# A change to a kernel

A Trainium2 kernel in Tile for eight cores. Each change is traced through the code before it is run; then its result is given, and at the end why.

## The inputs

From the reference program:

~~~python
kernel_name = 'mk_seq_postln_d2_jaxref_r8_070d94'
~~~

The reference program's inputs, by name, type and shape, before any split over the cores:

~~~text
L0_attn_x: bfloat16 [1, 2048, 128]
L0_attn_Wq: bfloat16 [128, 1024]
L0_attn_Wk: bfloat16 [128, 1024]
L0_attn_Wv: bfloat16 [128, 1024]
L0_attn_Wo: bfloat16 [1024, 128]
L0_attn_bo: bfloat16 [128]
L0_ffn_W1: bfloat16 [512, 128]
L0_ffn_b1: bfloat16 [512]
L0_ffn_W2: bfloat16 [128, 512]
L0_ffn_b2: bfloat16 [128]
L1_attn_qkv_w: bfloat16 [192, 128]
L1_attn_qkv_alpha: bfloat16 [192, 1]
L1_attn_bias_q: bfloat16 [1, 16, 1, 1]
L1_attn_bias_k: bfloat16 [1, 16, 1, 1]
L1_attn_q_alpha: bfloat16 [1, 16, 1, 1]
L1_attn_q_zp: bfloat16 [1, 16, 1, 1]
L1_attn_k_alpha: bfloat16 [1, 16, 1, 1]
L1_attn_k_zp: bfloat16 [1, 16, 1, 1]
L1_attn_v_alpha: bfloat16 [1, 16, 1, 1]
L1_attn_v_zp: bfloat16 [1, 16, 1, 1]
L1_attn_attn_alpha: bfloat16 [1, 16, 1, 1]
L1_attn_attn_zp: bfloat16 [1, 16, 1, 1]
L1_attn_proj_w: bfloat16 [128, 64]
L1_attn_proj_b: bfloat16 [128]
L1_attn_proj_alpha: bfloat16 [128, 1]
L1_ffn_Wg: bfloat16 [128, 16]
L1_ffn_bg: bfloat16 [16]
L1_ffn_W1: bfloat16 [16, 128, 512]
L1_ffn_b1: bfloat16 [16, 512]
L1_ffn_W2: bfloat16 [16, 512, 128]
L1_ffn_b2: bfloat16 [16, 128]
~~~

## The kernel

This version passes the check below. Parts that the changes do not touch are left out, as marked.

~~~python
import numpy as np
import ml_dtypes
from concourse import mybir
import concourse.bass as bass
BF = mybir.dt.bfloat16
F32 = mybir.dt.float32
F16 = mybir.dt.float16
A = mybir.AluOpType
ACTF = mybir.ActivationFunctionType
AX = mybir.AxisListType
NT = 16
MAG = 12582912.0
XS = 2.0 ** -20
QOFF = 1152.0
def input_shard_spec():
    return {}
def _tables():
# ... lines 18 to 23 left out
    before = np.broadcast_to((c[None, :] < c[:, None])[:, None, :], (8, 128, 8)).astype(np.float32)
# ... lines 25 to 30 left out
    hmask = (hd[:, None] // 4 == np.arange(16)[None, :]).astype(np.float32)
# ... lines 32 to 40 left out
def kernel(tc, ins, outs):
    nc = tc.nc
    out = outs[0]
    cmask_d, cf_d, cb_d, kidx_d, orow_d = [nc.inline_tensor(a, name=n) for a, n in zip(_tables(), ("tcmask", "tcf", "tcb", "tkidx", "torow"))]
    V, S, G, T, D = nc.vector, nc.scalar, nc.gpsimd, nc.tensor, nc.sync
    groups = [list(range(8))]
    pid = nc.scalar.partition_id()
    import contextlib
    es = contextlib.ExitStack()
    with es:
        cst = es.enter_context(tc.tile_pool(name="cst", bufs=1))
        wk = es.enter_context(tc.tile_pool(name="wk", bufs=2))
        es0 = es.enter_context(contextlib.ExitStack())
        c0p = es0.enter_context(tc.tile_pool(name="c0p", bufs=1))
        esw = es0.enter_context(contextlib.ExitStack())
        sqp = esw.enter_context(tc.tile_pool(name="sqp", bufs=1))
        w0 = esw.enter_context(tc.tile_pool(name="w0", bufs=2))
        es2 = es.enter_context(contextlib.ExitStack())
        ps = es2.enter_context(tc.tile_pool(name="ps", bufs=2, space=bass.MemoryType.PSUM))
        pacc = es2.enter_context(tc.tile_pool(name="pacc", bufs=1, space=bass.MemoryType.PSUM))
        def big(shape, dt=F32):
# ... lines 62 to 67 stand in the diff
        cf = cst.tile([128, 162], F32, name="cf")
        cmask = cst.tile([128, 1, 24], BF, name="cmask")
        xk = c0p.tile([128, NT, 128], BF, name="xk")
        wq = c0p.tile([128, 1024], BF, name="wq")
        wkk = c0p.tile([128, 1024], BF, name="wkk")
# ... lines 73 to 76 left out
        D.dma_start(out=cb[:, 0:128], in_=cb_d[:, 0:128])
        S.dma_start(out=xo[:], in_=xov[bass.ds(pid, 1)].rearrange("c p a d -> (c p) a d"))
        D.dma_start(out=wq[:, 0:256], in_=ins["L0_attn_Wq"][:, 0:256])
        D.dma_start(out=wkk[:, 0:256], in_=ins["L0_attn_Wk"][:, 0:256])
        D.dma_start(out=xk[:, 0:8, :], in_=xkv[:, 0:8, :])
        S.dma_start(out=cmask[:, 0, :], in_=cmask_d[bass.ds(pid, 1), :, :].rearrange("c p m -> (c p) m"))
        D.dma_start(out=wq[:, 256:1024], in_=ins["L0_attn_Wq"][:, 256:1024])
        D.dma_start(out=wkk[:, 256:1024], in_=ins["L0_attn_Wk"][:, 256:1024])
        D.dma_start(out=xk[:, 8:16, :], in_=xkv[:, 8:16, :])
        D.dma_start(out=cb[:, 128:512], in_=cb_d[:, 128:512])
        D.dma_start(out=wv[:], in_=ins["L0_attn_Wv"][:])
        D.dma_start(out=wo[:], in_=ins["L0_attn_Wo"].rearrange("(c p) o -> p c o", p=128))
        D.dma_start(out=cf[:], in_=cf_d[:])
        identb = cb[:, 0:128]
        onesb = cb[:, 128:256]
        preb = cb[:, 256:384]
        selb = cb[0:16, 384:512]
        hmask = cf[:, 128:144]
        iota16 = cf[:, 146:162]
# ... lines 96 to 101 left out
        D.dma_start(out=w1[:], in_=ins["L0_ffn_W1"].rearrange("(c p) d -> p c d", p=128))
        w2 = c0p.tile([128, 512], BF, name="w2")
        D.dma_start(out=w2[:], in_=ins["L0_ffn_W2"][:])
# ... lines 105 to 115 left out
        D.dma_start(out=pw[:], in_=ins["L1_attn_proj_w"][:])
        pal = cst.tile([128, 1], BF, name="pal")
        D.dma_start(out=pal[:], in_=ins["L1_attn_proj_alpha"][:])
# ... lines 119 to 123 left out
        D.dma_start(out=rows[0:64], in_=ins["L1_ffn_b1"].rearrange("e (c p) -> (e c) p", p=128))
        D.dma_start(out=rows[64:68], in_=ins["L0_ffn_b1"].rearrange("(c p) -> c p", p=128))
        pb = bcast_row("pb", ins["L1_attn_proj_b"][:], 128)
        wg = cst.tile([128, 16], BF, name="wg")
        D.dma_start(out=wg[:], in_=ins["L1_ffn_Wg"][:])
        bg = bcast_row("bg", ins["L1_ffn_bg"][:], 16)
        eb2 = cst.tile([16, 128], BF, name="eb2")
        D.dma_start(out=eb2[:], in_=ins["L1_ffn_b2"][:])
        ew1 = cst.tile([128, 16, 512], BF, name="ew1")
        ew2 = cst.tile([128, 16, 4, 128], BF, name="ew2")
# ... lines 134 to 137 left out
        tp = aux([128, 2, 128], BF)
# ... lines 139 to 180 left out
        tiny = cst.tile([128, 1], BF, name="tiny")
# ... lines 182 to 191 left out
        def proj2(g):
            pts = [aux([128, 2, 256]) for j in range(2)]
# ... lines 194 to 196 left out
            dst = qp[:, 4 * g:4 * g + 4, :].rearrange("p (i j) q -> p j i q", j=2)
# ... lines 198 to 232 left out
        def bh(hf):
            pts = [aux([128, 4, 128]) for j in range(2)]
# ... lines 235 to 238 left out
            dst = Bh[:, 8 * hf:8 * hf + 8, :].rearrange("p (i j) q -> p j i q", j=2)
# ... lines 240 to 255 left out
        def tern1():
# ... lines 257 to 261 left out
            for k in range(2):
                neg = w0.tile([128, 512], BF, tag="neg", name="neg", bufs=1)
                V.tensor_scalar(neg[:], wsrc(k), thr[:, 1, k:k + 1], None, A.is_lt)
                terns[k] = w0.tile([128, 512], BF, tag="tern", name="tern", bufs=2)
                V.scalar_tensor_tensor(terns[k][:], wsrc(k), thr[:, 0, k:k + 1], neg[:], A.is_gt, A.subtract)
        def tern2(k):
            tp = aux([128, 4, 128], BF)
            for i in range(4):
                T.transpose(tp[:, i, :], terns[k][:, 128 * i:128 * i + 128], identb)
            S.copy((w1T, w2T)[k][:], tp[:])
        def round_(dst, src, eng=V):
            eng.tensor_scalar(dst, src, MAG, None, A.add)
            eng.tensor_scalar(dst, dst, MAG, None, A.subtract)
        qalf = cst.tile([128, 3], F32, name="qalf")
        qri = cst.tile([128, 3], F32, name="qri")
        qwT = cst.tile([128, 3, 128], BF, name="qwT")
        qwi = cst.tile([128, 3, 128], BF, name="qwi")
        def qw1():
            V.tensor_copy(qalf[:], qal[:])
            V.reciprocal(qri[:], qalf[:])
            t0 = w0.tile([128, 3, 128], F32, tag="qw0", name="qw0", bufs=1)
            for s in range(3):
                V.tensor_scalar(t0[:, s], qw[:, s, :], qri[:, s:s + 1], 7.0, A.mult, A.min)
            V.tensor_scalar(t0[:], t0[:], -8.0, MAG, A.max, A.add)
            V.tensor_scalar(qwi[:], t0[:], MAG, None, A.subtract)
        def qw2():
            tp = aux([128, 3, 128], BF)
            for s in range(3):
# ... lines 290 to 297 stand in the diff
            t0 = w0.tile([128, 64], F32, tag="pw0", name="pw0", bufs=1)
# ... lines 299 to 311 stand in the diff
        aal = cst.tile([128, 16], BF, name="aal")
        ri = cst.tile([128, 10], F32, name="ri")
        zr = cst.tile([128, 10], F32, name="zr")
        cqk = cst.tile([128, 1], F32, name="cqk")
        vsc = cst.tile([128, 16], F32, name="vsc")
        azo = cst.tile([128, 16], F32, name="azo")
        qA = cst.tile([128, 2], F32, name="qA")
        qB = cst.tile([128, 2], F32, name="qB")
        qZ = cst.tile([128, 2], F32, name="qZ")
        vA = cst.tile([128, 1, 16, 4], F32, name="vA")
        vB = cst.tile([128, 16], F32, name="vB")
        b1f = cst.tile([128, 4], F32, name="b1f")
        eb1f = cst.tile([128, 16, 4], F32, name="eb1f")
        def prm1():
            pt = aux([128, 128])
            T.matmul(pt[:, 0:10], lhsT=selb, rhs=prm[:], start=True, stop=True)
            for i in range(4):
                T.matmul(pt[:, 32 + 16 * i:48 + 16 * i], lhsT=prm[:, 6 + i:7 + i].broadcast_to([16, 128]), rhs=cb[0:16, 0:16], start=True, stop=True)
            V.tensor_copy(pf[:], pt[:, 0:10])
            V.tensor_copy(hr[:].rearrange("p i h -> p (i h)"), pt[:, 32:96])
            tp = aux([128, 68], BF)
            T.transpose(tp[:], rows[:], identb[0:68, 0:68])
            V.tensor_copy(eb1f[:].rearrange("p e c -> p (e c)"), tp[:, 0:64])
            V.tensor_copy(b1f[:], tp[:, 64:68])
        safe1 = cst.tile([128, 1], F32, name="safe1")
        cqs = cst.tile([128, 1], F32, name="cqs")
# ... lines 338 to 345 left out
        def prm2():
# ... lines 347 to 364 left out
            V.scalar_tensor_tensor(lim[:, 2:3], lim[:, 2:3], 4.0, cqk[:], A.mult, A.mult)
            V.tensor_scalar(lim[:, 3:4], lim[:, 2:3], 60.0, None, A.is_lt)
            V.scalar_tensor_tensor(lim[:, 2:3], lim[:, 2:3], -60.0, lim[:, 3:4], A.is_gt, A.mult)
            V.scalar_tensor_tensor(lim[:, 3:4], pf[:, 8:9], 1e-6, lim[:, 2:3], A.is_gt, A.mult)
            V.scalar_tensor_tensor(lim[:, 4:5], pf[:, 8:9], 1e6, lim[:, 3:4], A.is_lt, A.mult)
            V.scalar_tensor_tensor(ok1[:], zr[:, 9:10], -128.5, lim[:, 4:5], A.is_gt, A.mult)
            flag(flag1, ok1[:], 127.5)
            pt = aux([128, 1])
            T.matmul(pt[:], lhsT=ok1[:].broadcast_to([128, 128]), rhs=ones1[:], start=True, stop=True)
            V.tensor_scalar(safe1[:], pt[:], 127.5, None, A.is_gt)
            V.tensor_tensor(cqs[:], safe1[:], cqk[:], A.mult)
            vr = wk.tile([128, 16], F32, tag="vr", name="vr", bufs=1)
            V.reciprocal(vr[:], hr[:, 0])
            V.tensor_tensor(vA[:, 0], qav[:].rearrange("p (h d) -> p h d", h=16), vr[:].unsqueeze(2).broadcast_to([128, 16, 4]), A.mult)
            round_(vB[:], hr[:, 1])
            V.tensor_scalar(vB[:], vB[:], QOFF, None, A.add)
        Wb = cst.tile([128, 8, 128], BF, name="Wb")
        def wb():
            G.tensor_tensor(Wb[:], identb.unsqueeze(1).broadcast_to([128, 8, 128]), cmask[:, 0, 16:24].unsqueeze(2).broadcast_to([128, 8, 128]), A.mult)
            G.tensor_tensor(Wb[:], Wb[:], preb.unsqueeze(1).broadcast_to([128, 8, 128]), A.add)
        nhalf = cst.tile([128, 2], F32, name="nhalf")
        G.memset(nhalf[:], -0.5)
        steps0 = [[[(0, 0)], [(1, 0), (7, 112)]], [[(2, 0), (6, 96)], [(3, 0), (5, 80)]], [[(4, 0)]]]
        steps1 = [[[(2 * i, 0)], [(2 * i + 1, 0)]] for i in range(4)] + [[[(t + 8, o) for t, o in sl] for sl in st] for st in steps0]
        UNITS = [(0, 0), (1, 0), (0, 1), (0, 2), (0, 3), (1, 1), (1, 2), (1, 3)]
        STEPS = [(a, g, i, st) for a, g in UNITS for i, st in enumerate((steps0, steps1)[a])]
# ... lines 391 to 396 stand in the diff
        def q0(a, t):
            return max(0, 16 * (t - 8 * a))
        def logits(n):
            a, g, i, st = STEPS[n]
            pt = big([128, 2, 4, 128])
            for j, sl in enumerate(st):
# ... lines 403 to 405 left out
            E = w0.tile([128, 2, 4, 128], BF, tag="E", name="E", bufs=8)
            Es[n] = E
            if len(st) == 2:
                S.activation(E[:], pt[:], ACTF.Exp)
            else:
                S.activation(E[:, 0, :, 0:64], pt[:, 0, :, 0:64], ACTF.Exp)
            if st[0][0][0] >= 8 * a:
                ns = len(st)
                G.tensor_tensor(E[:, 0:ns, :, 0:16], E[:, 0:ns, :, 0:16], cmask[:, :, 0:16].unsqueeze(1).broadcast_to([128, ns, 4, 16]), A.mult)
                for j, sl in enumerate(st):
                    for t, off in sl[1:]:
                        G.tensor_tensor(E[:, j, :, off:off + 16], E[:, j, :, off:off + 16], cmask[:, :, 0:16].broadcast_to([128, 4, 16]), A.mult)
        def esum(n):
            a, g, i, st = STEPS[n]
            u = UNITS.index((a, g))
            E = Es[n]
# ... lines 422 to 441 stand in the diff
            return fs
        def pv(n):
            a, g, i, st = STEPS[n]
            u = UNITS.index((a, g))
            if i == 0:
                ots[u] = pacc.tile([128, 4, 128], F32, name=f"ot{u % 2}")
            for j, sl in enumerate(st):
                for t, off in sl:
                    q = q0(a, t)
                    T.matmul(ots[u][:, :, q:128], lhsT=xk[:, t, :], rhs=Es[n][:, j, :, off:off + 128 - q], start=(t == 0), stop=(t == 4 + 8 * a))
        def gend0(u):
            otbs[u] = w0.tile([128, 4, 128], BF, tag="otb", name="otb", bufs=3)
# ... lines 454 to 465 stand in the diff
            yps[u] = aux([128, 4, 128])
            for h in range(4):
                T.matmul(yps[u][:, h, :], lhsT=otbs[u][:, h, :], rhs=Bh[:, 4 * UNITS[u][1] + h, :], start=True, stop=True)
# ... lines 469 to 476 stand in the diff
            V.bn_stats(st[:], src[:, a, :])
            V.bn_aggr(mv[:], st[:])
            ve = wk.tile([128, 1], F32, tag=f"ve{a}", name="ve")
            V.tensor_scalar(ve[:], mv[:, 1:2], 1e-5, None, A.add)
            rs = wk.tile([128, 1], F32, tag=f"rs{a}", name="rs")
            G.tensor_tensor(rs[:], ve[:], nhalf[:, 0:1], A.pow)
            return mv, rs
        def layernorm2(dst, src, a, mv, rs):
            V.tensor_scalar(dst[:, a, :], src[:, a, :], mv[:, 0:1], rs[:], A.subtract, A.mult)
# ... lines 486 to 492 stand in the diff
            return slice(128 * a, 128 * a + 128)
        x1 = cst.tile([128, 2, 128], F16, name="x1")
        x1t = cst.tile([128, 256], F16, name="x1t")
        x1b = cst.tile([128, 2, 128], F32, name="x1b")
        x2 = cst.tile([128, 2, 128], F16, name="x2")
        x2t = cst.tile([128, 256], F16, name="x2t")
        x2b = cst.tile([128, 2, 128], F32, name="x2b")
        ff = [cst.tile([128, 2, 256], F16, name=f"ff{i}") for i in range(2)]
        y1 = cst.tile([128, 2, 128], F32, name="y1")
        mine = cst.tile([128, 384], BF, name="mine")
        every = cst.tile([128, 8, 384], BF, name="every")
# ... lines 504 to 517 stand in the diff
                if c % 2 == 0:
                    S.activation(ff[0][:, c // 2, half(a)], pts[0][:, c // 2, :], ACTF.Relu, bias=b1f[:, c:c + 1])
# ... lines 520 to 526 stand in the diff
            lnst[a] = layernorm1(y1, a)
        def c4(a):
# ... lines 529 to 561 stand in the diff
                orow = fb.tile([128, 2], F32, name="orow")
                D.dma_start(out=kidx[:], in_=kidx_d[:].partition_broadcast(128))
                S.dma_start(out=orow[:], in_=orow_d[bass.ds(pid, 1)].rearrange("c p a -> (c p) a"))
                mk = fb.tile([128, 2048], F32, name="mk")
# ... lines 566 to 570 left out
                D.dma_start(out=xk[:], in_=xkv)
                for g in range(4):
                    proj2(g)
                for hf in range(2):
                    tp = big([128, 8, 128], BF)
# ... lines 576 to 578 left out
                for a in range(2):
                    G.tensor_tensor(y[:, a, :], xo[:, a, :], bo[:], A.add)
                    V.tensor_scalar(mk[:], kidx[:], orow[:, a:a + 1], -1e9, A.is_gt, A.mult)
                    with tc.For_i(0, 16, 1) as h:
                        for j in range(2):
                            pt = big([128, 1024])
                            for i in range(2):
                                T.matmul(pt[:, 512 * i:512 * i + 512], lhsT=qp[:, bass.ds(h, 1), half(a)].rearrange("p o q -> p (o q)"), rhs=xT[:, 8 * j + 4 * i:8 * j + 4 * i + 4, :], start=True, stop=True)
                            V.tensor_tensor(sm[:, 1024 * j:1024 * j + 1024], pt[:], mk[:, 1024 * j:1024 * j + 1024], A.add)
                        V.tensor_reduce(m[:, 0:1], sm[:], AX.X, A.max)
                        V.tensor_scalar(m[:, 0:1], m[:, 0:1], -1.0, None, A.mult)
                        S.activation(P[:].rearrange("p t k -> p (t k)"), sm[:], ACTF.Exp, bias=m[:, 0:1], accum_out=m[:, 1:2])
                        V.reciprocal(m[:, 2:3], m[:, 1:2])
                        for j in range(2):
                            tp = aux([128, 8, 128], BF)
# ... lines 594 to 596 left out
                        pt = aux([128, 128])
                        for t in range(16):
                            T.matmul(pt[:], lhsT=xk[:, t, :], rhs=PT[:, t, :], start=(t == 0), stop=(t == 15))
                        V.tensor_copy(ob[:], pt[:])
# ... lines 601 to 606 stand in the diff
        at(0, wk_t, 2, 8)
        at(0, x_t, 1)
        at(1, lambda: square("x1", xth(1)))
        at(4, lambda: square("q1", qpg(1)))
# ... lines 611 to 630 left out
        at(23, pw2)
        stts = {}
        for u in range(7):
            at(END[u] + 3, gend1, u)
# ... lines 635 to 641 stand in the diff
                logits(n)
            for f in tasks[n]:
                f()
            fs = [esum(n - 1) if 1 <= n < NS + 1 else [], gend3(stts[n]) if n in stts else []]
# ... lines 646 to 649 left out
            if n >= 2:
                pv(n - 2)
                if n - 2 in END:
                    gend0(END.index(n - 2))
        gend1(7)
# ... lines 655 to 686 stand in the diff
        G.memset(ones16[:], 1.0)
        vcor = cst.tile([128, 16, 4], F32, name="vcor")
        vF = cst.tile([128, 2, 64], F32, name="vF")
        def vsum():
            vs = aux([128, 64])
            for kt in range(16):
                T.matmul(vs[:], lhsT=ones16[:], rhs=v16[:, kt // 2, kt % 2, :], start=(kt == 0), stop=(kt == 15))
            V.tensor_tensor(vcor[:], vs[:].rearrange("p (h d) -> p h d", h=16), azo[:].unsqueeze(2).broadcast_to([128, 16, 4]), A.mult)
            V.tensor_tensor(vF[:], vcor[:].rearrange("p h d -> p (h d)").unsqueeze(1).broadcast_to([128, 2, 64]), oF[:], A.subtract)
        obank = pacc.tile([128, 512], F32, name="ot0")
        oacc = obank[:, 0:128].rearrange("p (a c) -> p a c", a=2)
        rb = cst.tile([128, 32], BF, name="rb")
        E1, sms, Rs, tqs = {}, {}, {}, {}
        def logits1(n):
            h, s = divmod(n, 4)
            if s == 0:
                E1[h] = w1p.tile([128, 16, 256], BF, tag="EE", name="EE", bufs=4)
            pt = big([128, 4, 256])
            for j in range(4):
                kt = 4 * s + j
                T.matmul(pt[:, j, :], lhsT=every[:, kt // 2, 128 * (kt % 2):128 * (kt % 2) + 128], rhs=Q[:, h, :], start=True, stop=True)
            S.activation(E1[h][:, 4 * s:4 * s + 4, :], pt[:], ACTF.Exp)
        def sums(n):
            h, s = divmod(n, 4)
            if s == 0:
                sms[h] = pacc.tile([128, 2], F32, name="ot1")
# ... lines 713 to 716 left out
            if s == 3:
                with nc.allow_low_precision(reason="multiplies bf16 values"):
                    V.reciprocal(rb[:, 2 * h:2 * h + 2], sm[:])
        def rbc(h):
            rp = aux([128, 2, 128])
            for a in range(2):
                T.matmul(rp[:, a, :], lhsT=rb[:, 2 * h + a:2 * h + a + 1].broadcast_to([128, 128]), rhs=identb, start=True, stop=True)
            R = w1p.tile([128, 1, 256], BF, tag="R", name="R", bufs=2)
            V.tensor_copy(R[:, 0, :], rp[:].rearrange("p a q -> p (a q)"))
            Rs[h] = R
        def nrm(h, lo, n, eng):
            eng.tensor_tensor(E1[h][:, lo:lo + n], E1[h][:, lo:lo + n], Rs[h][:].broadcast_to([128, n, 256]), A.mult)
        def qnt(h, lo, n):
            if lo == 0:
                tqs[h] = w1p.tile([128, 16, 256], F16, tag="tq", name="tq", bufs=2)
            V.tensor_scalar(tqs[h][:, lo:lo + n], E1[h][:, lo:lo + n], azo[:, h:h + 1], QOFF + 127.0, A.add, A.min)
        def pv1(n):
            h, s = divmod(n, 4)
            a = s // 2
            for kt in range(8 * (s % 2), 8 * (s % 2) + 8):
                T.matmul(oacc[:, a, 4 * h:4 * h + 4], lhsT=tqs[h][:, kt, 128 * a:128 * a + 128], rhs=v16[:, kt // 2, kt % 2, 4 * h:4 * h + 4], start=(kt == 0), stop=(kt == 15))
        def attention1_with_max():
            with tc.tile_pool(name="fb1", bufs=1) as fb:
                P = fb.tile([128, 2048], F32, name="P")
                t16 = fb.tile([128, 16, 128], F16, name="t16")
# ... lines 742 to 759 stand in the diff
                            S.activation(P[:, 1024 * j:1024 * j + 1024], pts[j][:], ACTF.Exp, bias=m[:, 0:1], accum_out=m[:, 2 + j:3 + j])
                        V.tensor_tensor(m[:, 4:5], m[:, 2:3], m[:, 3:4], A.add)
                        V.tensor_tensor(m[:, 4:5], m[:, 4:5], hr[:, 2, bass.ds(h, 1)], A.mult)
                        V.reciprocal(m[:, 5:6], m[:, 4:5])
                        tf = t16[:].rearrange("p t k -> p (t k)")
                        V.tensor_scalar(tf, P[:], m[:, 5:6], m[:, 6:7], A.mult, A.add)
                        V.tensor_scalar(tf, tf, QOFF + 127.0, QOFF - 128.0, A.min, A.max)
                        for j in range(2):
                            tp = aux([128, 8, 128], F16)
                            for i in range(8):
                                T.transpose(tp[:, i, :], t16[:, 8 * j + i, :], identh[:])
                            V.tensor_copy(PT[:, 8 * j:8 * j + 8], tp[:])
# ... lines 772 to 799 stand in the diff
        gs = cst.tile([128, 2], F32, name="gs")
        ex = cst.tile([128, 2, 16], F32, name="ex")
        oh = cst.tile([128, 2, 16], F32, name="oh")
        ohb = cst.tile([128, 2, 16], BF, name="ohb")
# ... lines 804 to 822 stand in the diff
        with tc.If(redo1 != 0, preferred_fallthrough_block=False):
            attention1_with_max()
        SLAG, PVLAG, N1 = 2, 11, 64
        with tc.manual_schedule():
            for n in range(N1 + PVLAG):
                h, s = divmod(n - SLAG - 4, 4)
                live = 0 <= h < 16
                if n < N1:
# ... lines 831 to 833 left out
                if SLAG <= n < N1 + SLAG:
                    sums(n - SLAG)
                if live and s == 0:
                    nrm(h, 12, 4, G)
                    nrm(h, 0, 8, V)
                    nrm(h, 8, 4, V)
                    qnt(h, 0, 12)
                if live and s == 3:
# ... lines 842 to 859 stand in the diff
        ohT = cst.tile([16, 2, 128], BF, name="ohT")
        V.tensor_copy(ohT[:], tp[:])
        pt = aux([128, 2, 128])
        acc = cst.tile([128, 2, 128], F32, name="acc")
# ... lines 864 to 917 stand in the diff
~~~

## The check

Each version is built for the chip and then run in the instruction-level simulator with its race detector on. The run must end, and the outputs must be finite and agree with the reference within bounds. A version can fail by a data race, a semaphore race, a deadlock, NaN or inf, wrong values, a read of memory that it has not written, or a refusal by the build. The simulator fills memory that was never written with NaN and refuses most reads of bytes that still belong to an earlier tile. Tile gives a tile its slot at its first write; tiles of one tag take their slots in the order in which the code first writes them, while other ready work may be reordered; a deadlock over slots is found when the kernel is built.

## Change 1, to the kernel above

~~~diff
--- before.py
+++ after.py
@@ -62,6 +62,8 @@
             return ps.tile(shape, dt, tag="big", name="big")
         def aux(shape, dt=F32):
             return ps.tile(shape, dt, tag="aux", name="aux")
+        def room(a, shape, dt=F32):
+            return (big, aux)[a](shape, dt)
         x = ins["L0_attn_x"][0]
         xo = cst.tile([128, 2, 128], BF, name="xo")
         cb = cst.tile([128, 512], BF, name="cb")
@@ -290,8 +292,7 @@
                 T.transpose(tp[:, s, :], qwi[:, s, :], identb)
             S.copy(qwT[:], tp[:])
         palf = cst.tile([128, 2], F32, name="palf")
-        pwT = cst.tile([64, 128], F16, name="pwT")
-        pwi = cst.tile([128, 64], BF, name="pwi")
+        pwT = cst.tile([128, 128], F16, name="pwT")
         def pw1():
             V.tensor_copy(palf[:, 0:1], pal[:])
             V.reciprocal(palf[:, 1:2], palf[:, 0:1])
@@ -299,13 +300,13 @@
             V.tensor_scalar(t0[:], pw[:], palf[:, 1:2], 7.0, A.mult, A.min)
             V.tensor_scalar(t0[:], t0[:], -8.0, MAG, A.max, A.add)
             V.tensor_scalar(t0[:], t0[:], MAG, palf[:, 0:1], A.subtract, A.mult)
-            V.tensor_copy(pwi16[:], t0[:])
-        pwi16 = cst.tile([128, 64], F16, name="pwi16")
+            V.tensor_copy(pwi16[:], t0[:].unsqueeze(1).broadcast_to([128, 2, 64]))
+        pwi16 = cst.tile([128, 2, 64], F16, name="pwi16")
         identh = cst.tile([128, 128], F16, name="identh")
         G.tensor_copy(identh[:], identb)
         def pw2():
-            tp = aux([64, 128], F16)
-            T.transpose(tp[:], pwi16[:], identh[:])
+            tp = aux([128, 128], F16)
+            T.transpose(tp[:], pwi16[:].rearrange("p a c -> p (a c)"), identh[:])
             S.copy(pwT[:], tp[:])
         pf = cst.tile([128, 10], F32, name="pf")
         hr = cst.tile([128, 4, 16], F32, name="hr")
@@ -391,6 +392,7 @@
         NS = len(STEPS)
         START = [n for n, st in enumerate(STEPS) if st[2] == 0]
         END = [n - 1 for n in START[1:]] + [NS - 1]
+        PSUMS = (7,)
         lall = cst.tile([128, 8, 4], F32, name="lall")
         rall = cst.tile([128, 8, 4], F32, name="rall")
         Es, Esum, ots, otbs, yps = {}, {}, {}, {}, {}
@@ -422,20 +424,23 @@
             if i == 0:
                 Esum[u] = w0.tile([128, 2, 4, 128], BF, tag="Esum", name="Esum", bufs=2)
             M = Esum[u]
+            if u in PSUMS and i < 4:
+                return []
             if a == 1 and i < 4:
                 if i == 0:
                     return []
                 return [lambda: V.tensor_tensor(M[:], (Es[n - 1] if i == 1 else M)[:], E[:], A.add)]
             fs = []
+            diag = 8 if u in PSUMS else 0
             def add(j, t, off):
                 q = q0(a, t)
-                k = j if a == 1 else 0
-                prev = E[:, 0, :, 16:128] if t == 1 else M[:, k, :, q:128]
+                k = j if a == 1 and u not in PSUMS else 0
+                prev = E[:, 0, :, 16:128] if t == diag + 1 else M[:, k, :, q:128]
                 V.tensor_tensor(M[:, k, :, q:128], prev, E[:, j, :, off:off + 128 - q], A.add)
             for k in range(2):
                 for j, sl in enumerate(st):
                     for t, off in sl[k:k + 1]:
-                        if t == 0:
+                        if t == diag:
                             G.tensor_copy(M[:, 0, :, 0:16], E[:, 0, :, 0:16])
                         else:
                             fs.append(lambda j=j, t=t, off=off: add(j, t, off))
@@ -454,12 +459,16 @@
             S.copy(otbs[u][:], ots[u][:])
         def gend1(u):
             lp = aux([128, 4])
-            for h in range(4):
-                parts = [Esum[u][:, 0, h, :]]
-                if UNITS[u][0] == 1:
-                    parts.append(Esum[u][:, 1, h, :])
-                for k, p in enumerate(parts):
-                    T.matmul(lp[:, h:h + 1], lhsT=p, rhs=tiny[:], start=(k == 0), stop=(k == len(parts) - 1))
+            M = Esum[u]
+            if u in PSUMS:
+                parts = [Es[n][:, j] for n in range(START[u], START[u] + 4) for j in range(2)] + [M[:, 0]]
+            elif UNITS[u][0] == 1:
+                parts = [M[:, 0], M[:, 1]]
+            else:
+                parts = [M[:, 0]]
+            for k, p in enumerate(parts):
+                for h in range(4):
+                    T.matmul(lp[:, h:h + 1], lhsT=p[:, h, :], rhs=tiny[:], start=(k == 0 and h == 0), stop=(k == len(parts) - 1), skip_group_check=True)
             V.tensor_copy(lall[:, u], lp[:])
             V.reciprocal(rall[:, u], lall[:, u])
         def gend2(u):
@@ -469,8 +478,13 @@
         def gend3(u):
             a = UNITS[u][0]
             def one(h):
-                V.scalar_tensor_tensor(y[:, a, :], yps[u][:, h, :], rall[:, u, h:h + 1], y[:, a, :], A.mult, A.add)
+                t = y[:, a, :] if h % 2 == 0 else y_odd[:, a, :]
+                if u == UNITS.index((a, 0)) and h == 1:
+                    V.tensor_scalar(t, yps[u][:, h, :], rall[:, u, h:h + 1], None, A.mult)
+                else:
+                    V.scalar_tensor_tensor(t, yps[u][:, h, :], rall[:, u, h:h + 1], t, A.mult, A.add)
             return [lambda h=h: one(h) for h in range(4)]
+        y_odd = cst.tile([128, 2, 128], F32, name="y_odd")
         def layernorm1(src, a):
             st = wk.tile([128, 6], F32, tag=f"st{a}", name="st")
             mv = wk.tile([128, 2], F32, tag=f"mv{a}", name="mv")
@@ -486,7 +500,7 @@
         def layernorm(dst, src, a):
             layernorm2(dst, src, a, *layernorm1(src, a))
         def transposed(dst, src, a):
-            tp = aux([128, 128], F16)
+            tp = room(a, [128, 128], F16)
             T.transpose(tp[:], src[:, a, :], identh[:])
             S.copy(dst[:, 128 * a:128 * a + 128], tp[:])
         def half(a):
@@ -504,14 +518,16 @@
         qhl = cst.tile([128, 256], BF, name="qhl")
         Q = cst.tile([128, 16, 256], BF, name="Q")
         lnst = {}
-        def c0(a):
+        def c0(a, odd=True):
+            if odd:
+                V.tensor_tensor(y[:, a, :], y[:, a, :], y_odd[:, a, :], A.add)
             lnst[a] = layernorm1(y, a)
         def c1(a):
             layernorm2(x1, y, a, *lnst[a])
             transposed(x1t, x1, a)
             G.tensor_tensor(x1b[:, a, :], x1[:, a, :], b2[:], A.add)
         def c2(a):
-            pts = [aux([128, 2, 128]) for j in range(2)]
+            pts = [room(a, [128, 2, 128]) for j in range(2)]
             for c in range(4):
                 T.matmul(pts[c % 2][:, c // 2, :], lhsT=w1T[:, c, :], rhs=x1t[:, half(a)], start=True, stop=True)
             for c in range(4):
@@ -520,7 +536,7 @@
                 else:
                     V.tensor_scalar(ff[1][:, c // 2, half(a)], pts[1][:, c // 2, :], b1f[:, c:c + 1], 0.0, A.add, A.max)
         def c3(a):
-            pt = aux([128, 128])
+            pt = room(a, [128, 128])
             for c in range(4):
                 T.matmul(pt[:], lhsT=ff[c % 2][:, c // 2, half(a)], rhs=w2T[:, c, :], start=(c == 0), stop=(c == 3))
             V.tensor_tensor(y1[:, a, :], pt[:], x1b[:, a, :], A.add)
@@ -529,33 +545,36 @@
             layernorm2(x2, y1, a, *lnst[a])
             transposed(x2t, x2, a)
             G.tensor_tensor(x2b[:, a, :], x2[:, a, :], pb[:], A.add)
-        def c5(a):
+        qk = [cst.tile([128, 256], F16, name=f"qk{i}") for i in range(2)]
+        def c5():
             pt = aux([128, 512])
-            T.matmul(pt[:, 0:128], lhsT=qwT[:, 1, :], rhs=x2t[:, half(a)], start=True, stop=True)
-            T.matmul(pt[:, 128:192], lhsT=x2t[:, half(a)], rhs=qwT[:, 2, 0:64], start=True, stop=True)
-            t0 = wk.tile([128, 128], F16, tag="qq", name="qq", bufs=2)
-            tv = wk.tile([128, 64], F32, tag="tv", name="tv", bufs=1)
-            tv16 = wk.tile([128, 16, 4], F16, tag="tv16", name="tv16", bufs=1)
-            vBb = vB[:].unsqueeze(2).broadcast_to([128, 16, 4])
-            S.activation(t0[:], pt[:, 0:128], ACTF.Identity, bias=qB[:, 1:2], scale=qA[:, 1:2])
-            V.tensor_tensor(tv[:], pt[:, 128:192], vA[:, 0].rearrange("p h d -> p (h d)"), A.mult)
+            T.matmul(pt[:, 0:256], lhsT=qwT[:, 1, :], rhs=x2t[:], start=True, stop=True)
+            for a in range(2):
+                T.matmul(pt[:, 256 + 64 * a:320 + 64 * a], lhsT=x2t[:, half(a)], rhs=qwT[:, 2, 0:64], start=True, stop=True)
+            t0 = qk[1]
+            tv = wk.tile([128, 2, 64], F32, tag="tv", name="tv", bufs=1)
+            tv16 = wk.tile([128, 2, 16, 4], F16, tag="tv16", name="tv16", bufs=1)
+            vBb = vB[:].unsqueeze(1).unsqueeze(3).broadcast_to([128, 2, 16, 4])
+            S.activation(t0[:], pt[:, 0:256], ACTF.Identity, bias=qB[:, 1:2], scale=qA[:, 1:2])
+            V.tensor_tensor(tv[:], pt[:, 256:384].rearrange("p (a f) -> p a f", a=2), vA[:, 0].rearrange("p h d -> p (h d)").unsqueeze(1).broadcast_to([128, 2, 64]), A.mult)
+            V.tensor_tensor(tv16[:], tv[:].rearrange("p a (h d) -> p a h d", h=16), vBb, A.add)
             V.tensor_scalar(t0[:], t0[:], QOFF + 7.0, QOFF - 8.0, A.min, A.max)
-            V.tensor_tensor(tv16[:], tv[:].rearrange("p (h d) -> p h d", h=16), vBb, A.add)
-            V.tensor_scalar(mine[:, half(a)], t0[:], qZ[:, 1:2], None, A.subtract)
             V.tensor_scalar(tv16[:], tv16[:], QOFF + 7.0, QOFF - 8.0, A.min, A.max)
-            V.tensor_tensor(mine[:, 256 + 64 * a:320 + 64 * a].rearrange("p (h d) -> p h d", h=16), tv16[:], vBb, A.subtract)
-        def c6(a, scale=None):
-            pt = aux([128, 128])
-            T.matmul(pt[:], lhsT=qwT[:, 0, :], rhs=x2t[:, half(a)], start=True, stop=True)
-            t0 = wk.tile([128, 128], F16, tag="qq", name="qq", bufs=2)
-            qs = wk.tile([128, 128], F32, tag="qs", name="qs", bufs=1)
-            qhi = wk.tile([128, 128], BF, tag="qhi", name="qhi", bufs=1)
-            S.activation(t0[:], pt[:], ACTF.Identity, bias=qB[:, 0:1], scale=qA[:, 0:1])
-            V.tensor_scalar(t0[:], t0[:], QOFF + 7.0, QOFF - 8.0, A.min, A.max)
-            V.tensor_scalar(qs[:], t0[:], qZ[:, 0:1], (scale or cqs)[:], A.subtract, A.mult)
-            V.tensor_copy(qhi[:], qs[:])
-            V.tensor_copy(qhl[0:64, half(a)], qs[0:64])
-            V.tensor_tensor(qhl[64:128, half(a)], qs[64:128], qhi[64:128], A.subtract)
+            V.tensor_scalar(mine[:, 0:256], t0[:], qZ[:, 1:2], None, A.subtract)
+            V.tensor_tensor(mine[:, 256:384].rearrange("p (a h d) -> p a h d", a=2, h=16), tv16[:], vBb, A.subtract)
+        def c6():
+            pt = aux([128, 256])
+            T.matmul(pt[:], lhsT=qwT[:, 0, :], rhs=x2t[:], start=True, stop=True)
+            S.activation(qk[0][:], pt[:], ACTF.Identity, bias=qB[:, 0:1], scale=qA[:, 0:1])
+        def c7(scale):
+            t0 = wk.tile([128, 256], F16, tag="qq", name="qq", bufs=1)
+            qs = wk.tile([128, 256], F32, tag="qs", name="qs", bufs=1)
+            qhi = wk.tile([128, 256], BF, tag="qhi", name="qhi", bufs=1)
+            V.tensor_scalar(t0[:], qk[0][:], QOFF + 7.0, QOFF - 8.0, A.min, A.max)
+            V.tensor_scalar(qs[:], t0[:], qZ[:, 0:1], scale[:], A.subtract, A.mult)
+            V.tensor_copy(qhi[64:128], qs[64:128])
+            V.tensor_copy(qhl[0:64], qs[0:64])
+            V.tensor_tensor(qhl[64:128], qs[64:128], qhi[64:128], A.subtract)
         def attention0_with_max():
             with tc.tile_pool(name="fb0", bufs=1) as fb:
                 kidx = fb.tile([128, 2048], F32, name="kidx")
@@ -601,6 +620,9 @@
                         pt = aux([128, 128])
                         T.matmul(pt[:], lhsT=ob[:], rhs=Bh[:, bass.ds(h, 1), :].rearrange("p o d -> p (o d)"), start=True, stop=True)
                         V.scalar_tensor_tensor(y[:, a, :], pt[:], m[:, 2:3], y[:, a, :], A.mult, A.add)
+        def qmasks():
+            for h in range(16):
+                V.tensor_scalar(Q[:, h, :], qhl[:], hmask[:, h:h + 1], None, A.mult)
         tasks = {n: [] for n in range(NS + 3)}
         def at(n, f, *args):
             tasks[n].append(lambda: f(*args))
@@ -635,7 +657,7 @@
             n = max(END[u] + 5, 13 + u)
             at(n, gend2, u)
             stts[n] = u
-        for n, f in zip((24, 25, 26, 28, 29, 30), (c0, c1, c2, c3, c4, c5)):
+        for n, f in zip((24, 25, 26, 28, 29, 30, 31), ()):
             at(n, f, 0)
         for n in range(NS + 2):
             if n < NS:
@@ -655,32 +677,35 @@
         gend2(7)
         for f in gend3(7):
             f()
-        for f in (c0, c1, c2):
+        for f in (c0, c1, c2, c3):
             f(1)
+            f(0)
         lok = wk.tile([128, 32], F32, tag="lok", name="lok", bufs=1)
         lflat = lall[:].rearrange("p u h -> p (u h)")
         V.tensor_scalar(lok[:], lflat, 1e-34, safe["C"][:], A.is_gt, A.mult)
         with nc.allow_low_precision(reason="counts up to 32"):
             V.tensor_reduce(ok0[:], lok[:], AX.X, A.add)
         flag(flag0, ok0[:], 4095.5)
-        for f in (c3, c4, c5):
-            f(1)
+        c4(1)
+        c4(0)
+        c5()
+        c6()
         esw.close()
         redo0 = nc.values_load(flag0[:], min_val=0, max_val=1)
         with tc.If(redo0 != 0, preferred_fallthrough_block=False):
             attention0_with_max()
-            for f in (c0, c1, c2, c3, c4, c5):
+            for f in (lambda a: c0(a, False), c1, c2, c3, c4):
                 f(0)
                 f(1)
+            c5()
+            c6()
         es0.close()
         w1p = es.enter_context(tc.tile_pool(name="w1p", bufs=2))
         with tc.collective(replica_groups=groups, shared_outs=[every[:]], sems=1) as cc:
             cc.remote_dma_broadcast_einops(every[:], mine[:], remote_sem=cc.sems[0], repeat="R p f -> S p R f")
             cc.wait_inc(cc.sems[0], 16, acquire=[every[:]])
-        c6(0)
-        c6(1)
-        for h in range(16):
-            V.tensor_scalar(Q[:, h, :], qhl[:], hmask[:, h:h + 1], None, A.mult)
+        c7(cqs)
+        qmasks()
         v16 = cst.tile([128, 8, 2, 64], F16, name="v16")
         G.tensor_copy(v16[:], every[:, :, 256:384].rearrange("p R (a c) -> p R a c", a=2))
         ones16 = cst.tile([128, 128], F16, name="ones16")
@@ -742,18 +767,17 @@
                 PT = fb.tile([128, 16, 128], F16, name="PT")
                 m = fb.tile([128, 8], F32, name="m")
                 Qh = fb.tile([128, 256], BF, name="Qh")
-                for a in range(2):
-                    c6(a, cqk)
+                c7(cqk)
                 with tc.For_i(0, 16, 1) as h:
                     V.tensor_copy(m[:, 6:7], azo[:, bass.ds(h, 1)])
                     V.tensor_copy(m[:, 7:8], hmask[:, bass.ds(h, 1)])
                     V.tensor_scalar(Qh[:], qhl[:], m[:, 7:8], None, A.mult)
-                    for a in range(2):
+                    with tc.For_i(0, 2, 1) as a:
                         pts = [big([128, 1024]) for j in range(2)]
                         for j in range(2):
                             for i in range(2):
                                 r = 4 * j + 2 * i
-                                T.matmul(pts[j][:, 512 * i:512 * i + 512], lhsT=Qh[:, half(a)], rhs=every[:, r:r + 2, 0:256], start=True, stop=True)
+                                T.matmul(pts[j][:, 512 * i:512 * i + 512], lhsT=Qh[:, bass.ds(a * 128, 128)], rhs=every[:, r:r + 2, 0:256], start=True, stop=True)
                             V.tensor_reduce(m[:, j:j + 1], pts[j][:], AX.X, A.max)
                         V.tensor_scalar(m[:, 0:1], m[:, 0:1], m[:, 1:2], -1.0, A.max, A.mult)
                         for j in range(2):
@@ -772,28 +796,44 @@
                         pt = aux([128, 4])
                         for kt in range(16):
                             T.matmul(pt[:], lhsT=PT[:, kt, :], rhs=v16[:, kt // 2, kt % 2, bass.ds(4 * h, 4)], start=(kt == 0), stop=(kt == 15))
-                        V.tensor_copy(oF[:, a, bass.ds(4 * h, 4)], pt[:])
-        ao = cst.tile([128, 2, 16, 4], F32, name="ao")
-        aoh = cst.tile([128, 2, 64], F16, name="aoh")
-        ah = cst.tile([64, 256], F16, name="ah")
+                        V.tensor_copy(oF[:].rearrange("p a c -> p (a c)")[:, bass.ds(a * 64 + 4 * h, 4)], pt[:])
+        ao = cst.tile([128, 2, 64], F32, name="ao")
+        aoh = cst.tile([128, 2, 16, 4], F16, name="aoh")
+        ah = cst.tile([128, 128], F16, name="ah")
         y2 = cst.tile([128, 2, 128], F32, name="y2")
         x3 = cst.tile([128, 2, 128], F16, name="x3")
         x3h = cst.tile([128, 256], F16, name="x3h")
-        def p0(a):
-            V.scalar_tensor_tensor(ao[:, a].rearrange("p h d -> p (h d)"), oacc[:, a, :], safe1[:], vF[:, a], A.mult, A.subtract)
-            V.tensor_tensor(aoh[:, a].rearrange("p (h d) -> p h d", h=16), ao[:, a], vsc[:].unsqueeze(2).broadcast_to([128, 16, 4]), A.mult)
-        def p1(a):
-            tp = aux([64, 128], F16)
-            T.transpose(tp[:], aoh[:, a], identh[:])
-            S.copy(ah[:, half(a)], tp[:])
-        def p2(a):
-            pt = aux([128, 128])
-            T.matmul(pt[:], lhsT=ah[:, half(a)], rhs=pwT[:], start=True, stop=True)
-            V.tensor_tensor(y2[:, a, :], pt[:], x2b[:, a, :], A.add)
-            lnst[a] = layernorm1(y2, a)
-        def p3(a):
-            layernorm2(x3, y2, a, *lnst[a])
-            transposed(x3h, x3, a)
+        def layernorms(dst, src):
+            st = wk.tile([128, 2, 6], F32, tag="st2", name="st2", bufs=1)
+            mv = wk.tile([128, 2, 2], F32, tag="mv2", name="mv2", bufs=1)
+            ve = wk.tile([128, 2], F32, tag="ve2", name="ve2", bufs=1)
+            rs = wk.tile([128, 2], F32, tag="rs2", name="rs2", bufs=1)
+            for a in range(2):
+                V.bn_stats(st[:, a], src[:, a, :])
+            for a in range(2):
+                V.bn_aggr(mv[:, a], st[:, a])
+            V.tensor_scalar(ve[:], mv[:, :, 1], 1e-5, None, A.add)
+            G.tensor_tensor(rs[:], ve[:], nhalf[:], A.pow)
+            for a in range(2):
+                V.tensor_scalar(dst(a), src[:, a, :], mv[:, a, 0:1], rs[:, a:a + 1], A.subtract, A.mult)
+        def p0():
+            V.scalar_tensor_tensor(ao[:].rearrange("p a c -> p (a c)"), obank[:, 0:128], safe1[:], vF[:].rearrange("p a c -> p (a c)"), A.mult, A.subtract)
+            V.tensor_tensor(aoh[:], ao[:].rearrange("p a (h d) -> p a h d", h=16), vsc[:].unsqueeze(1).unsqueeze(3).broadcast_to([128, 2, 16, 4]), A.mult)
+        def p1():
+            tp = aux([128, 128], F16)
+            T.transpose(tp[:], aoh[:].rearrange("p a h d -> p (a h d)"), identh[:])
+            S.copy(ah[:], tp[:])
+        def p2():
+            pt = aux([128, 2, 128])
+            for a in range(2):
+                T.matmul(pt[:, a, :], lhsT=ah[64 * a:64 * a + 64, :], rhs=pwT[64 * a:64 * a + 64, :], start=True, stop=True)
+            V.tensor_tensor(y2[:], pt[:], x2b[:], A.add)
+        def p3():
+            layernorms(lambda a: x3[:, a, :], y2)
+            for a in range(2):
+                tp = aux([128, 128], F16)
+                T.transpose(tp[:], x3[:, a, :], identh[:])
+                (S.copy, V.tensor_copy)[a](x3h[:, half(a)], tp[:])
         lg = cst.tile([128, 2, 16], F32, name="lg")
         mx = cst.tile([128, 2], F32, name="mx")
         nmx = cst.tile([128, 2], F32, name="nmx")
@@ -804,19 +844,25 @@
         sc = cst.tile([128, 2, 16], F32, name="sc")
         mn = cst.tile([128, 2], F32, name="mn")
         gate = cst.tile([128, 2], F32, name="gate")
-        def p4(a):
-            pt = aux([128, 16])
-            T.matmul(pt[:], lhsT=x3h[:, half(a)], rhs=wg[:], start=True, stop=True)
-            V.tensor_tensor(lg[:, a, :], pt[:], bg[:], A.add)
-            V.tensor_reduce(mx[:, a:a + 1], lg[:, a, :], AX.X, A.max)
-            V.scalar_tensor_tensor(sc[:, a, :], lg[:, a, :], mx[:, a:a + 1], iota16, A.is_lt, A.add)
-            V.tensor_reduce(mn[:, a:a + 1], sc[:, a, :], AX.X, A.min)
-            V.tensor_scalar(ohb[:, a, :], iota16, mn[:, a:a + 1], None, A.is_equal)
-        def p5(a):
-            V.tensor_scalar(oh[:, a, :], iota16, mn[:, a:a + 1], None, A.is_equal)
-            V.tensor_scalar(nmx[:, a:a + 1], mx[:, a:a + 1], -1.0, None, A.mult)
-            S.activation(ex[:, a, :], lg[:, a, :], ACTF.Exp, bias=nmx[:, a:a + 1], accum_out=gs[:, a:a + 1])
-            V.reciprocal(gate[:, a:a + 1], gs[:, a:a + 1])
+        def every16(t):
+            return t[:].unsqueeze(2).broadcast_to([128, 2, 16])
+        iota2 = iota16.unsqueeze(1).broadcast_to([128, 2, 16])
+        def p4():
+            pt = aux([128, 2, 16])
+            for a in range(2):
+                T.matmul(pt[:, a, :], lhsT=x3h[:, half(a)], rhs=wg[:], start=True, stop=True)
+            V.tensor_tensor(lg[:], pt[:], bg[:].unsqueeze(1).broadcast_to([128, 2, 16]), A.add)
+            V.tensor_reduce(mx[:], lg[:], AX.X, A.max)
+            for a in range(2):
+                V.scalar_tensor_tensor(sc[:, a, :], lg[:, a, :], mx[:, a:a + 1], iota16, A.is_lt, A.add)
+            V.tensor_reduce(mn[:], sc[:], AX.X, A.min)
+            V.tensor_tensor(ohb[:], iota2, every16(mn), A.is_equal)
+        def p5():
+            V.tensor_scalar(nmx[:], mx[:], -1.0, None, A.mult)
+            for a in range(2):
+                S.activation(ex[:, a, :], lg[:, a, :], ACTF.Exp, bias=nmx[:, a:a + 1], accum_out=gs[:, a:a + 1])
+            V.tensor_tensor(oh[:], iota2, every16(mn), A.is_equal)
+            V.reciprocal(gate[:], gs[:])
         oF = cst.tile([128, 2, 64], F32, name="oF")
         G.memset(oF[:], 0.0)
         redo1 = nc.values_load(flag1[:], min_val=0, max_val=1)
@@ -842,18 +888,36 @@
                     qnt(h, 12, 4)
                 if n >= PVLAG:
                     pv1(n - PVLAG)
-                if n == N1 + 2:
+                if n == 40:
                     vsum()
-                    wb()
-        for f in (p0, p1, p2, p3, p4):
-            f(0)
-            f(1)
+        for f in (p0, p1, p2, p3):
+            f()
+        h1s, hbs = {}, {}
+        def ffn1(e):
+            h1 = big([128, 4, 256])
+            hbs[e] = (wk.tile([128, 3, 256], BF, tag="hba", name="hba", bufs=3), wk.tile([128, 1, 256], BF, tag="hbd", name="hbd", bufs=3))
+            for c in range(4):
+                T.matmul(h1[:, c, :], lhsT=ew1[:, e, 128 * c:128 * c + 128], rhs=x3h[:], start=True, stop=True)
+            V.tensor_scalar(hbs[e][1][:, 0, :], h1[:, 0, :], eb1f[:, e, 0:1], 0.0, A.add, A.max)
+            for c in range(1, 4):
+                S.activation(hbs[e][0][:, c - 1, :], h1[:, c, :], ACTF.Relu, bias=eb1f[:, e, c:c + 1])
+        def ffn2(e):
+            yp = pacc.tile([128, 2, 128], F32, name=f"ot{e % 2}")
+            for a in range(2):
+                for c in range(4):
+                    hb = hbs[e][1][:, 0] if c == 0 else hbs[e][0][:, c - 1]
+                    T.matmul(yp[:, a, :], lhsT=hb[:, 128 * a:128 * a + 128], rhs=ew2[:, e, c, :], start=(c == 0), stop=(c == 3))
+            for a in range(2):
+                V.scalar_tensor_tensor(acc[:, a, :], yp[:, a, :], oh[:, a, e:e + 1], acc[:, a, :], A.mult, A.add)
+        ffn1(0)
+        p4()
         oha = cst.tile([128, 8, 2, 16], BF, name="oha")
         with tc.collective(replica_groups=groups, shared_outs=[oha[:]], sems=1) as cc:
             cc.remote_dma_broadcast_einops(oha[:].rearrange("p R a e -> p R (a e)"), ohb[:].rearrange("p a e -> p (a e)"), remote_sem=cc.sems[0], repeat="R p f -> S p R f")
             cc.wait_inc(cc.sems[0], 16, acquire=[oha[:]])
-        p5(0)
-        p5(1)
+        ffn1(1)
+        p5()
+        wb()
         tp = aux([16, 2, 128], BF)
         for a in range(2):
             T.transpose(tp[:, a, :], ohb[:, a, :], identb)
@@ -864,54 +928,38 @@
         for a in range(2):
             T.matmul(pt[:, a, :], lhsT=ohT[:, a, :], rhs=eb2[:], start=True, stop=True)
         V.tensor_copy(acc[:], pt[:])
-        es2.close()
-        pm = es.enter_context(tc.tile_pool(name="pm", bufs=3, space=bass.MemoryType.PSUM))
-        h1s, hbs = {}, {}
-        def ffn1(e):
-            h1 = pm.tile([128, 4, 256], F32, tag="h1", name="h1")
-            hbs[e] = (wk.tile([128, 3, 256], BF, tag="hba", name="hba", bufs=3), wk.tile([128, 1, 256], BF, tag="hbd", name="hbd", bufs=3))
-            for c in range(4):
-                T.matmul(h1[:, c, :], lhsT=ew1[:, e, 128 * c:128 * c + 128], rhs=x3h[:], start=True, stop=True)
-            V.tensor_scalar(hbs[e][1][:, 0, :], h1[:, 0, :], eb1f[:, e, 0:1], 0.0, A.add, A.max)
-            for c in range(1, 4):
-                S.activation(hbs[e][0][:, c - 1, :], h1[:, c, :], ACTF.Relu, bias=eb1f[:, e, c:c + 1])
-        def ffn2(e):
-            yp = pm.tile([128, 2, 128], F32, tag="yp", name="yp", bufs=2)
-            for a in range(2):
-                for c in range(4):
-                    hb = hbs[e][1][:, 0] if c == 0 else hbs[e][0][:, c - 1]
-                    T.matmul(yp[:, a, :], lhsT=hb[:, 128 * a:128 * a + 128], rhs=ew2[:, e, c, :], start=(c == 0), stop=(c == 3))
-            for a in range(2):
-                V.scalar_tensor_tensor(acc[:, a, :], yp[:, a, :], oh[:, a, e:e + 1], acc[:, a, :], A.mult, A.add)
+        pv = cst.tile([128, 2, 16], F32, name="pv")
+        pos = cst.tile([128, 2], F32, name="pos")
+        gk = cst.tile([128, 2], F32, name="gk")
+        def positions():
+            pp = aux([128, 2, 16])
+            for a in range(2):
+                for c in range(8):
+                    T.matmul(pp[:, a, :], lhsT=Wb[:, c, :], rhs=oha[:, c, a, :], start=(c == 0), stop=(a == 0 and c == 7))
+                if a == 1:
+                    for c in range(8):
+                        T.matmul(pp[:, a, :], lhsT=onesb, rhs=oha[:, c, 0, :], start=False, stop=(c == 7))
+            V.tensor_tensor(pv[:], pp[:], oh[:], A.mult)
+            V.tensor_reduce(pos[:], pv[:], AX.X, A.add)
+            V.scalar_tensor_tensor(gk[:], pos[:], 127.5, gate[:], A.is_lt, A.mult)
         with tc.manual_schedule():
-            for e in range(18):
+            for e in range(2, 18):
                 if e < 16:
                     ffn1(e)
-                if e >= 2:
-                    ffn2(e - 2)
-        pp = pm.tile([128, 2, 16], F32, tag="yp", name="pp", bufs=2)
-        for a in range(2):
-            for c in range(8):
-                T.matmul(pp[:, a, :], lhsT=Wb[:, c, :], rhs=oha[:, c, a, :], start=(c == 0), stop=(a == 0 and c == 7))
-            if a == 1:
-                for c in range(8):
-                    T.matmul(pp[:, a, :], lhsT=onesb, rhs=oha[:, c, 0, :], start=False, stop=(c == 7))
-        pv = cst.tile([128, 2, 16], F32, name="pv")
-        V.tensor_tensor(pv[:], pp[:], oh[:], A.mult)
-        pos = cst.tile([128, 2], F32, name="pos")
-        V.tensor_reduce(pos[:], pv[:], AX.X, A.add)
-        gk = cst.tile([128, 2], F32, name="gk")
-        V.scalar_tensor_tensor(gk[:], pos[:], 127.5, gate[:], A.is_lt, A.mult)
+                if e == 10:
+                    positions()
+                ffn2(e - 2)
         y3 = cst.tile([128, 2, 128], F32, name="y3")
         for a in range(2):
             V.scalar_tensor_tensor(y3[:, a, :], acc[:, a, :], gk[:, a:a + 1], x3[:, a, :], A.mult, A.add)
-        x4 = cst.tile([128, 2, 128], BF, name="x4")
-        for a in range(2):
-            layernorm(x4, y3, a)
-        fin = cst.tile([128, 8, 256], BF, name="fin")
-        with tc.collective(replica_groups=groups, shared_outs=[fin[:]], sems=1) as cc:
-            cc.remote_dma_broadcast_einops(fin[:], x4[:].rearrange("p a d -> p (a d)"), remote_sem=cc.sems[0], repeat="R p f -> S p R f")
-            cc.wait_inc(cc.sems[0], 16, acquire=[fin[:]])
+        x4 = [cst.tile([128, 128], BF, name=f"x4{a}") for a in range(2)]
+        layernorms(lambda a: x4[a][:], y3)
+        fin = [cst.tile([128, 8, 128], BF, name=f"fin{a}") for a in range(2)]
+        with tc.collective(replica_groups=groups, shared_outs=[f[:] for f in fin], sems=2) as cc:
+            for a in range(2):
+                cc.remote_dma_broadcast_einops(fin[a][:], x4[a][:], remote_sem=cc.sems[a], repeat="R p f -> S p R f")
+            for a in range(2):
+                cc.wait_inc(cc.sems[a], 16, acquire=[fin[a][:]])
         ov = out[0].rearrange("(a p c) d -> a p c d", a=2, p=128, c=8)
         for a in range(2):
-            (D, S)[a].dma_start(out=ov[a], in_=fin[:, :, 128 * a:128 * a + 128])
+            (D, S)[a].dma_start(out=ov[a], in_=fin[a][:])
~~~

### Trace

1. The diff, hunk by hunk.
 - `room(a)`: picks tag "big" for a=0, "aux" for a=1.
 - `pwT`, `pwi16`: widened to 128 rows or columns, holding proj_w twice.
 - `PSUMS = (7,)`, `esum`, `gend1`: unit 7 sums E tiles on the PE, in one aux bank.
 - `gend3`, `y_odd`, `c0`: two accumulators, merged in `c0`.
 - c0 to c4 for a=0: leave the loop. `c5`, `c6`, `c7`: 256 wide, new `qk`.
 - `attention1_with_max`: runtime loop over a, indices `a * 128` and `a * 64 + 4 * h`.
 - p0 to p5: both halves at once; `layernorms` is new.
 - `vsum` at n == 40, `wb` later; experts use "big", `ot0`, `ot1`; `positions` at e == 10.
 - Last collective: two buffers, two semaphores.

2. Unit 7 sums. NS = 4·3 + 4·7 = 40, `START[7]` = 33, `END[7]` = 39. Do Es[33..36] survive to `gend1(7)`? Tag "E" has 8 slots; tiles 33 to 39 are seven and none follows. They hold. For i=4, t=8 copies M columns 0:16, and t=9 writes 16:128 from `E[:, 0, :, 16:128]` plus slice 1, columns 0:112. t=15 then adds at 112:128. At i=5, t=10, 11, 14, 13 add from columns 32, 48, 96, 80. At i=6, t=12 adds from 64. `M[:, 0]` is complete; `M[:, 1]` is unwritten for u=7, and `parts` names only `M[:, 0]`. Units with a=1 outside PSUMS reach these tests only with t ≥ 8, so `t == diag` and `t == diag + 1` never match there.

3. `gend1` flags: `start=(k == 0 and h == 0)`. The first matmul clears the bank's bits on all four quadrants; h=1..3 at k=0 find clear bits and overwrite; k=1 to 8 add to columns 0..3. By the Trainium skill's PSUM page, one first flag per bank with disjoint columns is the working idiom. The nine parts (8 E slices plus M) sum correctly.

4. `y_odd` first write: for u=0 (a=0) and u=1 (a=1), h=1 uses `tensor_scalar`, which writes without reading. The gend3 trips are n = 13, 14, 17, 20, 23, 30, 37, then unit 7, so h=3 follows h=1. `c0` adds the two. The fallback rebuilds `y` alone and calls `c0(a, False)`. Clean.

5. The zip with `()` schedules nothing; the chain runs later, `f(1)` then `f(0)`. `c2(0)` takes two "big" tiles and `c2(1)` two "aux"; each tag has 2 slots and each tile is read promptly. Could they starve? No earlier reader depends on a later tile. Banks: big 2×2, aux 2×1, ot0 and ot1 1 each, 8 in all.

6. `c5`: key output is columns 0:256, value outputs 256:320 and 320:384. Each is one matmul, so clearing bits loses no data. `tv16` near 1152 is F16 with spacing 1, as before. `c6` fills `qk[0]`; `c7` clamps into its own `t0`, so the fallback's `c7(cqk)` still finds raw values. `qhi[64:128]` is written before it is read. `mine` keeps its a, h, d layout.

7. Fallback loop: `Qh[:, bass.ds(a * 128, 128)]` reaches 256 and the oF index at most 64 + 60 + 4 = 128. Both are in bounds.

8. `p0`: one PSUM input and one SBUF input, 128 columns. `aoh` is [128,2,16,4]; its transpose puts half a on partitions 64a to 64a+63 of `ah`. `pwT` has proj_w transposed on both halves, because `pwi16` holds two copies. The arithmetic is right.

9. `p2` as the PE runs it: `pt = aux([128, 2, 128])` is 1 KiB, one bank.
 - a=0: `lhsT=ah[0:64]`, `rhs=pwT[0:64]`: K=64, array rows 0 to 63, output columns 0:128 on partitions 0..127.
 - a=1: `lhsT=ah[64:128]`, `rhs=pwT[64:128]`: array rows 64 to 127, output columns 128:256, same bank, all four quadrants.
 Does anything order them? The row position follows the operands' start partition, so these are two row tiles of one mode. The tensor page of the Trainium skill has matmuls on distinct row groups run concurrently, about 4 ns apart; pc-monotone completion does not stop overlap of two 128-column streams. Its PSUM page says different row tiles may not access one bank at once, that software must keep them apart, and that disjoint columns still raise the collision. Between the two matmuls stand no other engine's instruction and no wait; both inputs are ready after `ah` is copied. Two TensorE instructions under Tile get queue order only, and a row-tile pair sharing a PSUM tile is the case that this does not cover. The old `p2` had both halves on rows 0 to 63, in separate aux tiles.

10. Is there another such pair? `eb2` and `selb` matmuls start at row 0; the `wg`, `positions` and expert matmuls have K=128. Only `p2` writes one PSUM tile from two row tiles.

11. Expert part. `ffn2(0)` takes ot0 after `p0` has read `obank`; `ffn2(1)` takes ot1 after the last `sms` read. hba and hbd have 3 slots: experts 0, 1, 2 live, then `ffn2(0)` frees one before `ffn1(3)`. The last trip, e=17, runs `ffn2(15)`. `acc` is seeded before the loop. `positions` uses aux, `Wb`, `oha`, `oh` and `gate`, all written earlier. `vsum` at n=40 needs `v16`, `azo` and `oF`, also earlier.

12. `layernorms` writes both halves of `st`, `mv` and `ve` before `pow`; `nhalf` is [128,2]. The last collective waits for 16 on each semaphore for its own buffer, and each output DMA reads its own `fin[a]`.

13. Weighing: attention sums, queries and experts hold by steps 2 to 6 and 11. The fault is step 9, two row tiles writing one PSUM bank with nothing between them, met on every schedule since no wait or drain orders the pair on the PE. The values would otherwise be right, so the expected failure is the bank conflict; the residual doubt is whether the check models row-tile concurrency.

Verdict before the run: it fails with a data race (chance of passing: 23 in 100).

### Result

The version failed with a data race.

~~~text
concourse.bass_interp.WorkerRaceCondition: Worker process crashed during simulation: 1 (exit code 1), 2 (exit code 1), 3 (exit code 1), 4 (exit code 1), 5 (exit code 1), 6 (exit code 1), 7 (exit code 1), 8 (exit code 1)
Worker 1 raised bass_rust.PsumBankConflict: PSUM bank conflict (core 0): PE WRITE(aux_3482) and the earlier PE WRITE(aux_3482) both use PSUM bank 1, partitions 0-31, and nothing orders them: the earlier instruction is PE instruction #3601 and engine PE is only synchronized with PE instructions through #3599. PSUM collision: two Tensor Engine matmuls from different row tiles (stationary operands at SBUF partitions 0 and 64, tiling mode 64x128) write the same PSUM bank quadrant (partitions 0-127 and 0-127) without ordering. The PE array runs different row tiles of one tiling mode concurrently; o [cut]
Prior Instruction I-3483 :  PE Matmult out=[dt.float32@aux_3482_set:[[256, 128], [1, 128]]] in=[dt.float16@pwT_279_set:[[128, 64], [1, 128]], dt.float16@ah_1694_set:[[128, 64], [1, 128]]] start_tensor_calc=True stop_tensor_calc=True tile_size=(64, 128) tile_position=(0, 0) ldweights=False  layer=timed_kernel
Current Instruction I-3484 :  PE Matmult out=[dt.float32@aux_3482_set+128:[[256, 128], [1, 128]]] in=[dt.float16@pwT_279_set+8192:[[128, 64], [1, 128]], dt.float16@ah_1694_set+8192:[[128, 64], [1, 128]]] start_tensor_calc=True stop_tensor_calc=True tile_size=(64, 128) tile_position=(64, 0) ldweights=False  update:S[PE_88]+=2 layer=timed_kernel
Prior Instruction Traceback:
File "kernel.py", line 894, in kernel
f()
File "kernel.py", line 829, in p2
T.matmul(pt[:, a, :], lhsT=ah[64 * a:64 * a + 64, :], rhs=pwT[64 * a:64 * a + 64, :], start=True, stop=True)
~~~

## Trying a fix

Step 9 found it: I-3483 and I-3484 are the two matmuls of `p2`, at tile_position (0, 0) and (64, 0), both writing `aux_3482` in PSUM bank 1. The repair gives each row tile its own "aux" tile; the printed message is cut after the rule.

~~~diff
--- before.py
+++ after.py
@@ -825,8 +825,9 @@
             S.copy(ah[:], tp[:])
         def p2():
-            pt = aux([128, 2, 128])
-            for a in range(2):
-                T.matmul(pt[:, a, :], lhsT=ah[64 * a:64 * a + 64, :], rhs=pwT[64 * a:64 * a + 64, :], start=True, stop=True)
-            V.tensor_tensor(y2[:], pt[:], x2b[:], A.add)
+            pts = [aux([128, 128]) for a in range(2)]
+            for a in range(2):
+                T.matmul(pts[a][:], lhsT=ah[64 * a:64 * a + 64, :], rhs=pwT[64 * a:64 * a + 64, :], start=True, stop=True)
+            for a in range(2):
+                V.tensor_tensor(y2[:, a, :], pts[a][:], x2b[:, a, :], A.add)
         def p3():
             layernorms(lambda a: x3[:, a, :], y2)
~~~

Two live tiles never share a bank, so the row tiles may overlap safely. Tag "aux" has 2 slots and both fit; the transpose tile of `p1` is copied out before `ah` is ready, so no slot deadlock arises, and PSUM stays at 8 banks. The risk left is a second fault after `p2`, in the expert part or the last collective with its two semaphores, which the first run never reached. The trace finds none there. Chance of passing: 86 in 100.

The patched version passed the check.

The pass confirms that the two row tiles may run without added order once each writes its own "aux" tile; the patched version was not run on a chip. The patch cures the fault and keeps both row tiles and the doubled `pwT`. It gives up the shared PSUM tile, and with it the single 256-column add into `y2`, now two adds of 128 columns.

## Why change 1 failed

The deciding rule is on the Trainium skill's PSUM page: different row tiles of one tiling mode may not write one bank and quadrant at the same time, and software must order them. Queue order is all that stood between the two matmuls, and the message reports that as no order. Before the change both halves of `p2` used rows 0 to 63, so there was one row tile, and separate aux tiles.

A chip would be harmed too: that page measured such pairs as error 1004 at four or more fp32 columns per matmul, and each matmul here has 128.

The trace in hindsight. The forecast was right, and step 9 decided it.

Step 4 holds on a recount: the units take 3, 7, 3, 3, 3, 7, 7 and 7 steps, so END is 2, 9, 12, 15, 18, 25, 32 for u=0 to 6. `max(END[u] + 5, 13 + u)` then gives the trips 13, 14, 17, 20, 23, 30, 37, as the trace says.

Step 10's claim about `selb` and `eb2` holds in the printed code: they have K=16 from partition 0. The first result settles the doubt in step 13 about whether the check models row-tile concurrency, and the pass of the patched version shows that no second fault was hidden behind this one in the check.

To carry over. When two per-half matmuls are packed into one PSUM tile, check where their stationary operands start: with K of 64 or less, starts at partitions 0 and 64 make two row tiles, and with K of 32 or less so do any two different starts among 0, 32, 64 and 96. Different row tiles of one tiling mode must not write one bank and quadrant unordered, even at disjoint columns.
